# Finer progress counting on the expert down-projection semaphore, and the waits in the scalar and vector programs that read it

A Trainium2 kernel in raw Bass, reviewed for correctness before it was run.

## The reference

~~~python
import numpy as np
import jax
import jax.numpy as jnp
def _softmax(x, axis=-1):
    return jax.nn.softmax(x, axis=axis)
def _gelu(x):
    return jax.nn.gelu(x, approximate=True)
def _silu(x):
    return jax.nn.silu(x)
def _sigmoid(x):
    return jax.nn.sigmoid(x)
def _layernorm(x, axis=-1, eps=1e-05):
    m = jnp.mean(x, axis=axis, keepdims=True)
    v = jnp.var(x, axis=axis, keepdims=True)
    return (x - m) / jnp.sqrt(v + eps)
def _scatter_add(tgt, idx, src, axis=0):
    return tgt.at[idx].add(src)
def _segment_sum(src, seg, n):
    return jax.ops.segment_sum(src, seg, n)
kernel_name = 'mk_flamingo_gated_d1_seqx_r4_c8a348'
def setup_inputs(seed: int=0):
    np.random.seed(seed)
    _w = jnp.asarray
    def _rec_inputs():
        import jax
        import jax.numpy as jnp
        _rk = jax.random.key(seed)
        x = -0.0002928 + 1 * jax.random.normal(jax.random.fold_in(_rk, 1), (4, 512, 256), jnp.float32)
        _lenS = 512 - jax.random.randint(jax.random.fold_in(_rk, 7), (4,), 0, max(1, 512 // 4) + 1, jnp.int32)
        _lenS2 = 512 - jax.random.randint(jax.random.fold_in(_rk, 8), (4,), 0, max(1, 512 // 4) + 1, jnp.int32)
        _ctx_1024P = jax.random.normal(jax.random.fold_in(_rk, 11), (4, 16, 256), jnp.float32)
        _ctx_1024c = jax.random.dirichlet(jax.random.fold_in(_rk, 511), 0.3 * jnp.ones((16,), jnp.float32), (4, 512))
        _ctx_1024t = jnp.einsum('bsk,bkd->bsd', _ctx_1024c, _ctx_1024P)
        _ctx_1024t = _ctx_1024t * jax.lax.rsqrt(jnp.mean(jnp.square(_ctx_1024t)) + 1e-12) * 0.953939
        ctx_1024 = -1.39393e-06 + 0.999914 * (_ctx_1024t + 0.3 * jax.random.normal(jax.random.fold_in(_rk, 611), (4, 512, 256), jnp.float32))
        _g = jax.random.normal(jax.random.fold_in(_rk, 9001), (2, 1), jnp.float32)
        _g = jnp.sign(_g) * jnp.maximum(jnp.abs(_g), 1.0) + (_g == 0) * 1.0
        g_xattn = _g[0]
        g_ffn = _g[1]
        return (x, ctx_1024, g_xattn, g_ffn)
    x, ctx_1024, g_xattn, g_ffn = _rec_inputs()
    def _L0_xattn_setup():
        import jax, jax.numpy as jnp
        import numpy as np
        B, L, DIM = (2, 512, 256)
        H, DH, W = (16, 64, 64)
        ROPE_BASE = 10000.0
        def _rope(x):
            l, d = (x.shape[1], x.shape[3])
            freqs = 1.0 / ROPE_BASE ** (jnp.arange(0, d, 2, dtype=jnp.float32) / d)
            ang = jnp.arange(l, dtype=jnp.float32)[:, None] * freqs[None, :]
            cos = jnp.cos(ang)[None, :, None, :].astype(x.dtype)
            sin = jnp.sin(ang)[None, :, None, :].astype(x.dtype)
            xe, xo = (x[..., 0::2], x[..., 1::2])
            ye = xe * cos - xo * sin
            yo = xe * sin + xo * cos
            return jnp.stack([ye, yo], axis=-1).reshape(x.shape)
        key = jax.random.key(seed)
        ks = jax.random.split(key, 7)
        sh = (B, L, DIM)
        return {'q': jax.random.normal(ks[0], sh, jnp.float32), 'k': jax.random.normal(ks[1], sh, jnp.float32), 'v': jax.random.normal(ks[2], sh, jnp.float32), 'wq': jax.random.normal(ks[3], (H * DH, DIM), jnp.float32) * 0.02, 'wk': jax.random.normal(ks[4], (H * DH, DIM), jnp.float32) * 0.02, 'wv': jax.random.normal(ks[5], (H * DH, DIM), jnp.float32) * 0.02, 'wo': jax.random.normal(ks[6], (DIM, H * DH), jnp.float32) * 0.02}
    _L0_xattn_all = _L0_xattn_setup()
    _L0_xattn_in = {k: v for k, v in _L0_xattn_all.items() if k in ('wq', 'wk', 'wv', 'wo')}
    del _L0_xattn_all
    def _L0_ffn_setup():
        import jax, jax.numpy as jnp
        import numpy as np
        H_DIM, E_DIM = (256, 128)
        N_SHARED, N_ROUTED, TOP_K = (2, 16, 4)
        B, S = (4, 512)
        key = jax.random.key(seed)
        ks = jax.random.split(key, 6)
        sc = 1.0 / np.sqrt(H_DIM)
        ec = 1.0 / np.sqrt(E_DIM)
        return {'x': jax.random.normal(ks[0], (B, S, H_DIM), dtype=jnp.float32), 'shared_up': jax.random.uniform(ks[1], (N_SHARED, E_DIM, H_DIM), jnp.float32, -sc, sc), 'shared_down': jax.random.uniform(ks[2], (N_SHARED, H_DIM, E_DIM), jnp.float32, -ec, ec), 'routed_up': jax.random.uniform(ks[3], (N_ROUTED, E_DIM, H_DIM), jnp.float32, -sc, sc), 'routed_down': jax.random.uniform(ks[4], (N_ROUTED, H_DIM, E_DIM), jnp.float32, -ec, ec), 'router_w': jax.random.uniform(ks[5], (N_ROUTED, H_DIM), jnp.float32, -sc, sc)}
    _L0_ffn_all = _L0_ffn_setup()
    _L0_ffn_in = {k: v for k, v in _L0_ffn_all.items() if k in ('shared_up', 'shared_down', 'routed_up', 'routed_down', 'router_w')}
    del _L0_ffn_all
    return {'x': x, 'ctx_1024': ctx_1024, 'g_xattn': g_xattn, 'g_ffn': g_ffn, 'L0_xattn_wq': _L0_xattn_in['wq'], 'L0_xattn_wk': _L0_xattn_in['wk'], 'L0_xattn_wv': _L0_xattn_in['wv'], 'L0_xattn_wo': _L0_xattn_in['wo'], 'L0_ffn_shared_up': _L0_ffn_in['shared_up'], 'L0_ffn_shared_down': _L0_ffn_in['shared_down'], 'L0_ffn_routed_up': _L0_ffn_in['routed_up'], 'L0_ffn_routed_down': _L0_ffn_in['routed_down'], 'L0_ffn_router_w': _L0_ffn_in['router_w']}
def reference(x, ctx_1024, g_xattn, g_ffn, L0_xattn_wq, L0_xattn_wk, L0_xattn_wv, L0_xattn_wo, L0_ffn_shared_up, L0_ffn_shared_down, L0_ffn_routed_up, L0_ffn_routed_down, L0_ffn_router_w):
    import jax
    import jax.numpy as jnp
    def _L0_xattn_ref(q, k, v, wq, wk, wv, wo):
        import jax, jax.numpy as jnp
        import numpy as np
        B, L, DIM = (2, 512, 256)
        H, DH, W = (16, 64, 64)
        ROPE_BASE = 10000.0
        def _rope(x):
            l, d = (x.shape[1], x.shape[3])
            freqs = 1.0 / ROPE_BASE ** (jnp.arange(0, d, 2, dtype=jnp.float32) / d)
            ang = jnp.arange(l, dtype=jnp.float32)[:, None] * freqs[None, :]
            cos = jnp.cos(ang)[None, :, None, :].astype(x.dtype)
            sin = jnp.sin(ang)[None, :, None, :].astype(x.dtype)
            xe, xo = (x[..., 0::2], x[..., 1::2])
            ye = xe * cos - xo * sin
            yo = xe * sin + xo * cos
            return jnp.stack([ye, yo], axis=-1).reshape(x.shape)
        b, l, _ = q.shape
        qh = (q @ wq.T).reshape(b, l, H, DH)
        kh = (k @ wk.T).reshape(b, l, H, DH)
        vh = (v @ wv.T).reshape(b, l, H, DH).transpose(0, 2, 1, 3)
        qh = _rope(qh).transpose(0, 2, 1, 3)
        kh = _rope(kh).transpose(0, 2, 1, 3)
        scores = jnp.einsum('bhqd,bhkd->bhqk', qh, kh) * DH ** (-0.5)
        i = jnp.arange(l)[:, None]
        j = jnp.arange(l)[None, :]
        window_mask = (j <= i) & (j >= i - W)
        scores = jnp.where(window_mask, scores, -1e+30)
        probs = jax.nn.softmax(scores, axis=-1)
        out = jnp.einsum('bhqk,bhkd->bhqd', probs, vh)
        out = out.transpose(0, 2, 1, 3).reshape(b, l, H * DH)
        return out @ wo.T
    def _L0_ffn_ref(x, shared_up, shared_down, routed_up, routed_down, router_w):
        import jax, jax.numpy as jnp
        import numpy as np
        H_DIM, E_DIM = (256, 128)
        N_SHARED, N_ROUTED, TOP_K = (2, 16, 4)
        B, S = (4, 512)
        b, s, h = x.shape
        xt = x.reshape(-1, h)
        up_s = jnp.einsum('th,seh->tse', xt, shared_up)
        shared = jnp.einsum('tse,she->th', jax.nn.gelu(up_s, approximate=False), shared_down)
        probs = jax.nn.softmax(xt @ router_w.T, axis=-1)
        topk_p, topk_i = jax.lax.top_k(probs, TOP_K)
        gate = jnp.zeros_like(probs).at[jnp.arange(xt.shape[0])[:, None], topk_i].add(topk_p)
        up_r = jnp.einsum('th,reh->tre', xt, routed_up)
        act = jax.nn.gelu(up_r, approximate=False) * gate[:, :, None]
        routed = jnp.einsum('tre,rhe->th', act, routed_down)
        return (shared + routed).reshape(b, s, h)
    x = x + jnp.tanh(g_xattn[0]) * _L0_xattn_ref(_layernorm(x, axis=-1), ctx_1024, ctx_1024, L0_xattn_wq, L0_xattn_wk, L0_xattn_wv, L0_xattn_wo)
    x = x + jnp.tanh(g_ffn[0]) * _L0_ffn_ref(_layernorm(x, axis=-1), L0_ffn_shared_up, L0_ffn_shared_down, L0_ffn_routed_up, L0_ffn_routed_down, L0_ffn_router_w)
    return x
_drawn_inputs = setup_inputs
def setup_inputs(seed=0):
    import zlib
    import numpy as np
    out = dict(_drawn_inputs(seed))
    spreads = {}
    factors = {'L0_xattn_wq': 8.0, 'L0_xattn_wk': 8.0}
    for name, (base, spread) in spreads.items():
        noise = np.random.default_rng([zlib.crc32(name.encode()), seed]).standard_normal(out[name].shape)
        drawn = base * np.exp(spread * noise) if base else spread * noise
        out[name] = jnp.asarray(drawn.astype(out[name].dtype))
    for name, factor in factors.items():
        out[name] = (out[name] * factor).astype(out[name].dtype)
    return out
~~~

## The kernel before

This version passed the check below.

Parts that the change does not touch are left out, as marked.

~~~python
from contextlib import ExitStack
import numpy as np
from concourse import mybir
F32 = mybir.dt.float32
F32R = mybir.dt.float32r
ALU = mybir.AluOpType
ACT = mybir.ActivationFunctionType
AX_X = mybir.AxisListType.X
P = 128
B, L, D = 4, 512, 256
H, DH, W = 16, 64, 64
QUAD = 32
ROPE_BASE = 10000.0
KC = D // P
TT = L // P
G = 4
GD = G * DH
GROUPS = H // G
UNITS = B * GROUPS
CHUNKS = UNITS * G
NS, NR, TOPK = 2, 16, 4
NE = NS + NR
SENT = 8 - TOPK
EPS = 1e-5
SCALE = float(DH) ** -0.5
MASKED = -1e30
PIECE = KC * D
WPIECES = 4 * GROUPS
RAW = 4
WARM_UP = 3
BUFS = 4
ORDER = [("k", 0), ("v", 0), ("q", 0), ("k", 1), ("q", 1), ("v", 1), ("q", 2), ("k", 2), ("v", 2), ("y", 0),
         ("q", 3), ("k", 3), ("v", 3), ("y", 1), ("y", 2), ("y", 3)]
PIECE_OF = {name: i for i, name in enumerate(ORDER)}
LO_ON_V = (0, 1, 2, 4, 6, 7, 8, 10, 12, 14, 16, 18, 20)
OPENED = 5
CLOSING = 61
WEIGHT_STEPS = {5: 9, 6: 10, 7: 11, 8: 12, 9: 13, 11: 14, 13: 15, 41: 16, 45: 17, 49: 18, 51: 19, 53: 20, 55: 21}
PRELOADED = 4
# ... lines 40 to 42 left out
def build(nc, x_d, ctx_d, gx_d, gf_d, w_d, e_d, rw_d, cos_d, sin_d, mask_d, ident_d, out_d):
    with ExitStack() as ctx:
        def sb(name, shape, dt=F32):
            return ctx.enter_context(nc.sbuf_tensor(name, shape, dt))
        def sem(name):
            return ctx.enter_context(nc.semaphore(name))
        x = sb("x", [P, B, TT, D])
        wh = sb("wh", [P, NE, PIECE], F32R)
        wl = sb("wl", [P, NE, PIECE], F32R)
        raw = sb("raw", [P, RAW, PIECE])
        xTh = [sb(f"xTh{i}", [P, KC, L], F32R) for i in range(2)]
# ... lines 54 to 104 left out
        gT_d = nc.dram_tensor("gate_scratch", (B, NR, L), F32).ap()
        ring = [ctx.enter_context(nc.psum_tensor(f"ring{i}", [P, 2, L], F32)) for i in range(2)]
        psS = [ctx.enter_context(nc.psum_tensor(f"psS{i}", [P, TT, P], F32)) for i in range(2)]
        psT = ctx.enter_context(nc.psum_tensor("psT", [P, TT, P], F32))
        psO = ctx.enter_context(nc.psum_tensor("psO", [P, L], F32))
# ... lines 110 to 143 left out
        up_pe, f_gelu, f_mul = sem("up_pe"), sem("f_gelu"), sem("f_mul")
        f_hi, f_lo, down_pe = sem("f_hi"), sem("f_lo"), sem("down_pe")
        z_out, out_done = sem("z_out"), sem("out_done")
        def slot(i):
            return i if i < NE else i - NE
        def expert_piece(e):
            return WPIECES + e
# ... lines 151 to 180 left out
        transposed = {2 * p + 3: 2 * p for p in range(CHUNKS // 2)}
        experts = [(b, e) for b in range(B) for e in range(NE)]
        N = len(experts)
        after = {n: [] for n in range(N + 2)}
        for e in range(NS + PRELOADED, NE):
            after[e - PRELOADED].append(("w", expert_piece(e)))
        for b in range(B - 1):
            for e, kind in ((4, "stat"), (6, "norm_a"), (7, "norm_b"), (9, "xT"), (10, "r"), (11, "rexp"),
                            (12, "pick_a"), (13, "pick_b"), (15, "gT")):
                in_part = kind in ("stat", "norm_a", "norm_b", "xT")
                after[b * NE + e].append((kind, b + 1 + (B if in_part else 0)))
            after[b * NE + 15] += [("spread", 4 * (b + 1) + quarter) for quarter in range(4)]
        for b in range(B):
            after[b * NE + NE + 1].append(("z", b))
        in_ring = ("xT", "q", "k", "v", "y", "r", "gT")
        opening = [("k", 0), ("v", 0), ("q", 0), ("k", 1), ("q", 1), ("v", 1), ("q", 2)]
# ... lines 197 to 236 left out
        def wait_slot_free(eng, i):
            if i >= NE:
                kind, g = ORDER[slot(i)]
                eng.wait_ge(y_pe if kind == "y" else v_pe, (B - 1) * GROUPS + g + 1)
# ... lines 241 to 251 left out
        def _(sp):
# ... lines 253 to 303 left out
            def do(job):
                kind, n = job
                if kind == "w" and n + RAW < WPIECES + NE:
                    load_piece(n + RAW)
                elif kind == "q" and n % GROUPS == 0 and n // GROUPS + 1 < B:
# ... lines 309 to 348 left out
                pool.tensor_tensor(qT[:, n % 2, :, :], qT[:, n % 2, :, :], part,
                                   ALU.add).then_inc(qk_rot[0], 1)
            def rotate_pair(i, n, pair):
                part = swap[:, i, pair, :]
                dst = (qT, kT)[i][:, n % 2, pair, W * i:W * i + L]
                pool.wait_ge(qk_swap[i], rotated("qk"[i], n, pair))
                link(pool.tensor_tensor(part, part, sin[:, :], ALU.mult))
                pool.wait_ge(qk_mul[i], rotated("qk"[i], n, pair))
                pool.tensor_tensor(dst, dst, part, ALU.add).then_inc(qk_rot[i], 1)
            def divide(c):
                pool.wait_ge(s_inv, c + 1)
                pool.tensor_tensor(prob[:, c % BUFS, :, :], prob[:, c % BUFS, :, :],
                                   rinv[:, c % BUFS, :].unsqueeze(2).to_broadcast([P, TT, P]),
                                   ALU.mult).then_inc(s_norm, 1)
            def do(job):
                kind, n = job
                if kind == "w" and n not in LO_ON_V:
                    pool.wait_ge(w_hi, n + 1)
                    pool.tensor_tensor(wl[:, slot(n), :], raw[:, n % RAW, :],
                                       wh[:, slot(n), :].bitcast(F32),
                                       ALU.subtract).then_inc(w_lo_p, 1)
                elif kind == "ctx":
                    pool.wait_ge(c_hi, n + 2)
                    pool.tensor_tensor(xTl[1][:, :, :], craw[:, :, :], xTh[1][:, :, :].bitcast(F32),
                                       ALU.subtract).then_inc(c_lo, 1)
                elif kind == "stat":
                    pool.wait_ge(ln_stat, n + 1)
                    if n:
                        pool.wait_ge(ln_norm, n)
                    power = pool.tensor_tensor(rstd[:, :], vare[:, :], mhalf[:, :], ALU.pow)
                    if n == 0:
                        power.then_inc(ln_rstd, 1)
                        return
                    link(power)
                    pool.tensor_tensor(shift[:, :], nmean[:, :], rstd[:, :], ALU.mult).then_inc(ln_rstd, 1)
            do(("stat", 0))
            pool.wait_ge(ln_norm, 1)
            do(("w", 3))
            pool.wait_ge(in_rope, 32)
            rotate_pair(1, 0, 0)
            rotate_pair(1, 0, 1)
            rotate_pair(0, 0, 0)
            rotate_pair(0, 0, 1)
            do(("w", 5))
            divide(0)
            rotate_pair(1, 1, 0)
            divide(1)
            rotate_pair(0, 1, 0)
            rotate_pair(0, 1, 1)
            divide(2)
            rotate_pair(1, 1, 1)
            divide(3)
            for c, jobs in steps:
                u, k = divmod(c, G)
                if k == 1 and u + 1 < UNITS:
                    rotate_q(u + 1)
                if k == 2 and u + 1 < UNITS:
                    rotate_pair(1, u + 1, 0)
                divide(c - 1)
                if k == 2 and u + 1 < UNITS:
                    rotate_pair(1, u + 1, 1)
                for job in jobs:
                    do(job)
            for c in range(CLOSING - 1, CHUNKS):
                divide(c)
            for n in range(2, N + 2):
                for job in after[n]:
                    do(job)
        @block.scalar
        def _(act):
            def round_bank_pair(dst, job, ready, done):
                act.wait_ge(ready, job[1] + 1)
                two = banks(job)
                if job in ring_at:
                    act.activation(dst[:, :, :], both_banks(job)[:, :, :], ACT.Copy).then_inc(done, 1)
                else:
                    act.activation(dst[:, 0, :], two[0], ACT.Copy)
                    act.activation(dst[:, 1, :], two[1], ACT.Copy).then_inc(done, 1)
            def gelu(n):
                act.wait_ge(up_pe, n + 1)
                if n >= 2:
                    act.wait_ge(f_lo, n - 1)
                act.activation(act_g[:, n % 2, :], ring[0][:, n % 2, :],
                               ACT.Gelu).then_inc(f_gelu, 1)
            def round_gated(n):
                b, e = experts[n]
                if e < NS:
                    act.wait_ge(f_gelu, n + 1)
                else:
                    act.wait_ge(f_mul, b * NR + e - NS + 1)
                if n < NS:
                    act.wait_ge(v_pe, UNITS)
                elif n < NS + 2:
                    act.wait_ge(y_pe, UNITS)
                else:
                    act.wait_ge(down_pe, 2 * (n - 1))
                src = act_g if e < NS else act_f
                act.activation(gated_parts(n)[0], src[:, n % 2, :], ACT.Copy).then_inc(f_hi, 1)
            def expert(n):
                if 1 <= n <= N:
                    round_gated(n - 1)
                if n < N:
                    gelu(n)
            def do(job):
                kind, n = job
                if kind == "w":
                    act.wait_ge(in_raw[n % RAW], 16 * (n // RAW + 1))
                    wait_slot_free(act, n)
                    act.activation(wh[:, slot(n), :], raw[:, n % RAW, :], ACT.Copy).then_inc(w_hi, 1)
                elif kind == "ctx" and n == 0:
                    for kc in range(KC):
                        act.wait_ge(in_ctx0[kc], 16)
                        act.activation(xTh[1][:, kc, :], craw[:, kc, :], ACT.Copy).then_inc(c_hi, 1)
                elif kind == "ctx":
                    act.wait_ge(in_ctx, 16 * n)
                    act.wait_ge(v_pe, GROUPS * n)
                    act.activation(xTh[1][:, :, :], craw[:, :, :], ACT.Copy).then_inc(c_hi, 1)
                elif kind == "xT":
                    round_bank_pair(xTh[side(n)], job, xT_pe, xT_hi)
                elif kind == "v":
                    act.wait_ge(v_pe, n + 1)
                    if n >= 2:
                        act.wait_ge(oT_pe, 2 * (n - 1))
                        act.wait_ge(v_in[n % 2], 32 * (fillings(n) - 1))
                    act.activation(v_al[:, n % 2, :, :].rearrange("p t d -> p (t d)"),
                                   both_banks(job)[:, :, :].rearrange("p a n -> p (a n)"),
                                   ACT.Copy).then_inc(v_out, 1)
                elif kind == "expert":
                    expert(n)
                elif kind == "rexp":
                    act.wait_ge(r_sub, n + 1)
                    act.activation(lexp[:, :, :], lex[:, :, :], ACT.Exp).then_inc(r_exp, 1)
                elif kind in ("norm_a", "norm_b"):
                    normalise(n, kind)
            def normalise(j, kind):
                act.wait_ge(ln_rstd, j + 1)
                act.wait_ge(xT_pe, j)
                for t in range(TT // 2) if kind == "norm_a" else range(TT // 2, TT):
                    last = act.activation(xn[:, t, :], x[:, j % B, t, :], ACT.Identity,
                                          bias=shift[:, t:t + 1], scale=rstd[:, t:t + 1])
                if kind == "norm_b":
                    last.then_inc(ln_norm, 1)
            def softmax_numerator(c):
                act.wait_ge(s_max, c + 1)
                if c >= BUFS:
                    act.wait_ge(p_pe, c - BUFS + 1)
                for t in range(TT):
                    last = act.activation(prob[:, c % BUFS, t, :], sneg[c % BUFS][:, t, :], ACT.Exp,
                                          bias=nmax[:, c % 4, t:t + 1], scale=-1.0,
                                          accum_out=rsum[:, c % 4, t:t + 1])
                last.then_inc(s_exp, 1)
            def copy_transposed(c):
                act.wait_ge(p_pe, c + 1)
                if c >= 4:
                    act.wait_ge(oT_pe, c // 2 - 1)
                act.activation(pT[:, c % 4, :, :], psT[:, :, :], ACT.Copy).then_inc(p_out, 1)
            def round_att(p):
                act.wait_ge(oT_pe, p + 1)
                if p >= 2:
                    act.wait_ge(y_pe, p // 2)
                act.activation(oTh[:, p % 2, :], psO[:, :], ACT.Copy).then_inc(oT_hi, 1)
            for job in (("w", 0), ("ctx", 0), ("w", 1), ("w", 2), ("w", 3), ("xT", 0), ("w", 4), ("w", 5),
                        ("v", 0), ("w", 6)):
                do(job)
            act.wait_ge(in_const, consts)
            act.activation(tg[:, :], gates_in[:, :], ACT.Tanh).then_inc(tg_done, 1)
            act.activation(rw_parts[:, :, 0, :], rw[:, :, :], ACT.Copy).then_inc(rw_hi, 1)
            softmax_numerator(0)
            softmax_numerator(1)
            do(("w", 7))
            do(("v", 1))
            copy_transposed(0)
            copy_transposed(1)
            softmax_numerator(2)
            softmax_numerator(3)
            do(("w", 8))
            round_att(0)
            softmax_numerator(4)
            for c, jobs in steps:
                if c in transposed:
                    copy_transposed(transposed[c])
                if c in attended:
                    round_att(attended[c])
                softmax_numerator(c)
                if c in transposed:
                    copy_transposed(transposed[c] + 1)
                for job in jobs:
                    do(job)
            copy_transposed(58)
            softmax_numerator(61)
            copy_transposed(59)
# ... lines 540 to 562 left out
        def _(dve):
# ... lines 564 to 625 left out
                dve.wait_ge(r_pe, b + 1)
                link(dve.tensor_copy(lex[:, :, :], by_parts[:, :, 0, :]))
                link(dve.tensor_tensor(lex[:, :, :], lex[:, :, :], by_parts[:, :, 1, :], ALU.add))
                link(dve.tensor_reduce(lmax[:, :], lex[:, :, :], AX_X, ALU.max))
                dve.tensor_tensor(lex[:, :, :], lex[:, :, :],
                                  lmax[:, :].unsqueeze(2).to_broadcast([P, TT, NR]),
                                  ALU.subtract).then_inc(r_sub, 1)
            def pick_a(b):
                dve.wait_ge(r_exp, b + 1)
                link(dve.tensor_reduce(lsum[:, :], lexp[:, :, :], AX_X, ALU.add))
                link(dve.reciprocal(linv[:, :], lsum[:, :]))
                if b == 0:
                    dve.wait_ge(pool_init, 1)
                link(dve.tensor_tensor(pr[:, :, 0:NR], lexp[:, :, :],
                                       linv[:, :].unsqueeze(2).to_broadcast([P, TT, NR]), ALU.mult))
                for t in range(TT):
                    last = dve.max(top[:, t, :], pr[:, t, 0:NR])
                link(last)
            def pick_b(b):
                link(dve.memset(top[:, :, TOPK:8], -1.0))
                for t in range(TT):
                    last = dve.match_replace(rep[:, t, :], top[:, t, :], pr[:, t, :], -2.0)
                link(last)
                if b:
                    dve.wait_ge(gT_pe, b)
                dve.scalar_tensor_tensor(gate[:, :, :], rep[:, :, 0:NR], -1.5, pr[:, :, 0:NR],
                                         ALU.is_lt, ALU.mult).then_inc(r_gate, 1)
            def gated(n):
                b, e = experts[n]
                r = e - NS
                dve.wait_ge(f_gelu, n + 1)
                dve.wait_ge(gate_in[r], 16 * (b + 1))
                if b == 0 and r == 0:
                    dve.wait_ge(p_pe, CHUNKS)
                dve.wait_ge(f_hi, n - 1)
                dve.tensor_tensor(act_f[:, n % 2, :], act_g[:, n % 2, :], gate_bc[:, r, :],
                                  ALU.mult).then_inc(f_mul, 1)
            def rest_gated(n):
                b, e = experts[n]
                dve.wait_ge(f_hi, n + 1)
                hi, lo = gated_parts(n)
                src = act_g if e < NS else act_f
                dve.tensor_tensor(lo, src[:, n % 2, :], hi.bitcast(F32),
                                  ALU.subtract).then_inc(f_lo, 1)
            def expert(n):
                if 1 <= n <= N:
                    rest_gated(n - 1)
                if n < N and experts[n][1] >= NS:
                    gated(n)
            def do(job):
                kind, n = job
                if kind == "w" and n in LO_ON_V:
                    dve.wait_ge(w_hi, n + 1)
                    dve.tensor_tensor(wl[:, slot(n), :], raw[:, n % RAW, :],
                                      wh[:, slot(n), :].bitcast(F32), ALU.subtract
                                      ).then_inc(w_lo_v, 1)
                elif kind == "ctx" and n == 0:
                    for kc in range(KC):
                        dve.wait_ge(c_hi, kc + 1)
                        dve.tensor_tensor(xTl[1][:, kc, :], craw[:, kc, :], xTh[1][:, kc, :].bitcast(F32),
                                          ALU.subtract).then_inc(c_lo, 1)
                elif kind == "stat":
                    statistics(n)
                elif (kind, n) == ("norm", 0):
                    normalise_first()
                elif kind == "xT":
                    rest_bank_pair(xTl[side(n)], xTh[side(n)], job, xT_hi, xT_lo)
                elif kind in "qk":
                    rotate(job)
                elif kind == "y":
                    b = n // GROUPS
                    dve.wait_ge(y_pe, n + 1)
                    if n:
                        dve.wait_ge(y_out, n)
                    else:
                        dve.wait_ge(tg_done, 1)
                    dve.scalar_tensor_tensor(x[:, b, :, :].rearrange("p t d -> p (t d)"),
                                             both_banks(job)[:, :, :].rearrange("p a n -> p (a n)"),
                                             tg[:, 0:1], x[:, b, :, :].rearrange("p t d -> p (t d)"),
                                             ALU.mult, ALU.add).then_inc(y_out, 1)
                elif kind == "r":
                    router(n)
                elif kind == "pick_a":
                    pick_a(n)
                elif kind == "pick_b":
                    pick_b(n)
                elif kind == "gT":
                    dve.wait_ge(gT_pe, n + 1)
                    if n:
                        dve.wait_ge(gT_dram, 16 * n)
                    dve.tensor_copy(gT, banks(job)[0][0:NR, :]).then_inc(gT_out, 1)
                elif kind == "expert":
                    expert(n)
                elif kind == "z":
                    for t in range(TT):
                        dve.wait_ge(down_pe, 2 * NE * (n + 1) - 1 + t // 2)
                        dve.scalar_tensor_tensor(x[:, n, t, :], sums(n, t // 2)[:, t % 2 * D:t % 2 * D + D],
                                                 tg[:, 1:2], x[:, n, t, :],
                                                 ALU.mult, ALU.add).then_inc(z_out, 1)
            def score_max(c):
                dve.wait_ge(s_pe, c + 1)
                if c == 0:
                    dve.wait_ge(in_const, consts)
                if c >= BUFS:
                    dve.wait_ge(s_exp, c - BUFS + 1)
                for t in range(TT):
                    last = dve.tensor_tensor_reduce(sneg[c % BUFS][:, t, :], psS[c % 2][:, t, :],
                                                    mask[:, min(t, 1), :], -SCALE, -MASKED * 1e3,
                                                    ALU.add, ALU.min, nmax[:, c % 4, t:t + 1])
                last.then_inc(s_max, 1)
            def invert(c):
                dve.wait_ge(s_exp, c + 1)
                if c >= BUFS:
                    dve.wait_ge(s_norm, c - BUFS + 1)
                dve.reciprocal(rinv[:, c % BUFS, :], rsum[:, c % BUFS, :]).then_inc(s_inv, 1)
            def rest_att(p):
                dve.wait_ge(oT_hi, p + 1)
                dve.tensor_tensor(oTl[:, p % 2, :], psO[:, :], oTh[:, p % 2, :].bitcast(F32),
                                  ALU.subtract).then_inc(oT_lo, 1)
            for job in (("w", 0), ("ctx", 0), ("stat", 0), ("w", 1), ("w", 2), ("norm", 0)):
                do(job)
            rotate(("k", 0), 0)
            do(("xT", 0))
            rotate(("k", 0), 1)
            do(("w", 4))
            rotate(("q", 0))
            rotate(("k", 1), 0)
            score_max(0)
            score_max(1)
            rotate(("k", 1), 1)
            invert(0)
            rotate(("q", 1))
            invert(1)
            do(("w", 6))
            score_max(2)
            score_max(3)
            invert(2)
            do(("w", 7))
            invert(3)
            rest_att(0)
            score_max(4)
            score_max(5)
            rotate(("q", 2))
            do(("w", 8))
            for c, jobs in steps:
                if c == G + 3:
                    dve.wait_ge(rw_hi, 1)
                    dve.tensor_tensor(rw_parts[:, :, 1, :], rw[:, :, :],
                                      rw_parts[:, :, 0, :].bitcast(F32), ALU.subtract).then_inc(rw_lo, 1)
                if c % 2 == 0:
                    score_max(c)
                    score_max(c + 1)
                invert(c - 1)
                if c in attended:
                    rest_att(attended[c])
                for job in jobs:
                    do(job)
            invert(60)
            router(0)
            score_max(62)
            score_max(63)
            invert(61)
            rest_att(29)
            pick_a(0)
            pick_b(0)
            invert(62)
            invert(63)
            do(("y", UNITS - 2))
            do(("gT", 0))
            rest_att(30)
            expert(1)
            rest_gated(1)
            rest_att(31)
            gated(2)
            for job in after[2]:
                do(job)
            expert(3)
            do(("y", UNITS - 1))
            for job in after[3]:
                do(job)
            for n in range(4, N + 2):
                expert(n)
                for job in after[n]:
                    do(job)
        @block.tensor
        def _(pe):
            def product(out, stationary, moving, start=True, stop=True, check=False):
                n = len(stationary)
                for i, (s, m) in enumerate(zip(stationary, moving)):
                    for j, (a, b) in enumerate(products(s, m)):
                        last = pe.matmul(out, a, b, start=start and i == 0 and j == 0,
                                         stop=stop and i == n - 1 and j == 2,
                                         skip_group_check=check)
                return last
            def weights(i):
                pe.wait_ge(w_hi, i + 1)
                wait_w_lo(pe, i)
            def cols(i, a, n):
                return wh[:, slot(i), a:a + n], wl[:, slot(i), a:a + n]
            def keep_warm(count):
                bank = psS[0][:, :, :].rearrange("p t c -> p (t c)")
                for _ in range(count):
                    pe.matmul(bank, idle[:, 0:P], idle[:, :],
                              start=True, stop=True)
            def claim(job):
                if job == last_y:
                    pe.wait_ge(*released(ring_jobs[-1]))
                elif job in ring_at:
                    at = ring_jobs.index(job)
                    if at >= 2:
                        pe.wait_ge(*released(ring_jobs[at - 2]))
                elif job[0] == "xT" and job[1]:
                    pe.wait_ge(p_out, CHUNKS)
                    pe.wait_ge(oT_lo, CHUNKS // 2)
                    if job[1] > B + 1:
                        pe.wait_ge(gT_out, job[1] - B)
                elif job[0] == "r":
                    pe.wait_ge(xT_lo, B + job[1] + 1)
                elif job == ("gT", 0):
                    pe.wait_ge(s_max, CHUNKS)
                elif job[0] == "gT":
                    pe.wait_ge(r_sub, job[1] + 1)
            def up(n):
                b, e = experts[n]
                i = expert_piece(e)
                if b == 0:
                    weights(i)
                if n < 2:
                    pe.wait_ge(*released(("r", 0)))
                else:
                    pe.wait_ge(f_gelu, n - 1)
                if e == 0:
                    pe.wait_ge(xT_lo, B + b + 1)
                X = side(B + b)
                product(ring[0][:, n % 2, :], [cols(i, kc * P, P) for kc in range(KC)],
                        [(xTh[X][:, kc, :], xTl[X][:, kc, :]) for kc in range(KC)]
                        ).then_inc(up_pe, 1)
            def down(n):
                b, e = experts[n]
                i = expert_piece(e)
                pe.wait_ge(f_lo, n + 1)
                if e == 0:
                    if b >= 2:
                        pe.wait_ge(z_out, TT * (b - 1))
                    elif b:
                        pe.wait_ge(*released(last_y))
                    else:
                        pe.wait_ge(s_max, CHUNKS)
                        pe.wait_ge(gT_out, 1)
                hi, lo = gated_parts(n)
                for t in range(TT):
                    half, at = t // 2, (t % 2) * D
                    last = product(sums(b, half)[:, at:at + D],
                                   [(hi[:, t * P:(t + 1) * P], lo[:, t * P:(t + 1) * P])],
                                   [cols(i, D, D)], start=(e == 0 and t % 2 == 0), stop=(e == NE - 1),
                                   check=True)
                    if t % 2:
                        last.then_inc(down_pe, 1)
            def expert(n):
                if n < N - 1:
                    up(n)
                if n == N - 2:
                    up(n + 1)
                if n >= 4:
                    down(n - 2)
            def do(job):
                kind, n = job
                if kind not in in_ring:
                    return
                claim(job)
                two = banks(job)
                if kind == "xT":
                    if n == 0:
                        pe.wait_ge(in_ident, 16)
                    pe.wait_ge(ln_norm, n + 1)
                    for kc in range(KC):
                        for t in range(TT):
                            last = pe.transpose(two[kc][:, t * P:(t + 1) * P],
                                                xn[:, t, kc * P:(kc + 1) * P], ident[:, :])
                    last.then_inc(xT_pe, 1)
                elif kind in "qk":
                    b, g = divmod(n, GROUPS)
                    i = PIECE_OF[kind, g]
                    weights(i)
                    if kind == "q":
                        pe.wait_ge(xT_lo, b + 1)
                    elif n:
                        pe.wait_ge(c_lo, b + 2)
                    X = 0 if kind == "q" else 1
                    for half in range(2):
                        for kc in range(KC):
                            if (kind, n, half) == ("k", 0, 0):
                                pe.wait_ge(c_lo, kc + 1)
                            last = product(two[half], [cols(i, kc * D + half * P, P)],
                                           [(xTh[X][:, kc, :], xTl[X][:, kc, :])],
                                           start=kc == 0, stop=kc == KC - 1)
                        if n == 0 or half:
                            last.then_inc(qk_pe["qk".index(kind)], 1)
                elif kind == "v":
                    b, g = divmod(n, GROUPS)
                    i = PIECE_OF["v", g]
                    weights(i)
                    pe.wait_ge(c_lo, b + 2)
                    for t in range(TT):
                        last = product(two[t // 2][:, (t % 2) * GD:(t % 2 + 1) * GD],
                                       [(xTh[1][:, kc, t * P:(t + 1) * P],
                                         xTl[1][:, kc, t * P:(t + 1) * P]) for kc in range(KC)],
                                       [cols(i, kc * D, D) for kc in range(KC)])
                    last.then_inc(v_pe, 1)
                elif kind == "y":
                    i = PIECE_OF["y", n % GROUPS]
                    weights(i)
                    pe.wait_ge(oT_lo, 2 * (n + 1))
                    for t in range(TT):
                        last = product(two[t // 2][:, (t % 2) * D:(t % 2 + 1) * D],
                                       [(oTh[:, j, t * P:(t + 1) * P], oTl[:, j, t * P:(t + 1) * P])
                                        for j in range(2)],
                                       [cols(i, j * D, D) for j in range(2)])
                    last.then_inc(y_pe, 1)
                elif kind == "r":
                    pe.wait_ge(rw_lo, 1)
                    pe.wait_ge(xT_lo, B + n + 1)
                    X = side(B + n)
                    for t in range(TT):
                        for kc in range(KC):
                            for part in (xTh[X], xTl[X]):
                                last = pe.matmul(two[0][:, t * 2 * NR:(t + 1) * 2 * NR],
                                                 part[:, kc, t * P:(t + 1) * P],
                                                 rw_parts[:, kc, :, :].rearrange("p a e -> p (a e)"),
                                                 start=kc == 0 and part is xTh[X],
                                                 stop=kc == KC - 1 and part is xTl[X])
                    last.then_inc(r_pe, 1)
                elif kind == "gT":
                    pe.wait_ge(r_gate, n + 1)
                    for t in range(TT):
                        last = pe.transpose(two[0][0:NR, t * P:(t + 1) * P], gate[:, t, :], ident[:, :])
                    last.then_inc(gT_pe, 1)
            def scores(c):
                u, h = divmod(c, G)
                pe.wait_ge(qk_rot[0], joined("q", u, h // 2))
                pe.wait_ge(qk_rot[1], joined("k", u, h // 2))
                if c:
                    pe.wait_ge(s_max, c)
                for blk in range(L // W):
                    t, e = divmod(blk, 2)
                    for odd in range(2):
                        rows = slice(odd * DH, odd * DH + DH)
                        last = pe.matmul(psS[odd][e * W:(e + 1) * W, t, :],
                                         qT[rows, u % 2, h // 2, blk * W:(blk + 1) * W],
                                         kT[rows, u % 2, h // 2, blk * W:(blk + 2) * W],
                                         start=True, stop=True)
                        if blk == L // W - 1:
                            last.then_inc(s_pe, 1)
# ... lines 979 to 1057 left out
_OUT = ((B, L, D), "float32")
# ... lines 1059 to 1071 left out
def kernel(x, ctx_1024, g_xattn, g_ffn, L0_xattn_wq, L0_xattn_wk, L0_xattn_wv, L0_xattn_wo,
# ... lines 1073 to 1086 left out
    w = np.stack([by_kind[kind][g] for kind, g in ORDER])
    up = np.concatenate([a(L0_ffn_shared_up), a(L0_ffn_routed_up)]).reshape(NE, P, KC, P)
    up = up.transpose(0, 3, 2, 1).reshape(NE, P, D)
    down = np.concatenate([a(L0_ffn_shared_down), a(L0_ffn_routed_down)]).transpose(0, 2, 1)
    e = np.concatenate([up, down], 2)
# ... lines 1092 to 1097 left out
    args = [nc.dram_tensor(k, v.shape, F32, kind="ExternalInput").ap() for k, v in arrays.items()]
    args.append(nc.dram_tensor("out", (B, P, TT, D), F32, kind="ExternalOutput").ap())
# ... lines 1100 to 1103 left out
~~~

## The change

The down projection of each expert now reports every one of its four token tiles on `down_pe`, where it used to report each pair of tiles. The scalar engine's wait before it overwrites a gated operand, and the vector engine's wait before it folds a batch's sums into `x`, are restated in units of `TT` counts per expert. The final fold still waits for both tiles of a PSUM bank, so it never reads a bank that TensorE is still writing.

~~~diff
--- before.py
+++ after.py
@@ -440,9 +440,9 @@
                     act.wait_ge(v_pe, UNITS)
                 elif n < NS + 2:
                     act.wait_ge(y_pe, UNITS)
                 else:
-                    act.wait_ge(down_pe, 2 * (n - 1))
+                    act.wait_ge(down_pe, TT * (n - 1))
                 src = act_g if e < NS else act_f
                 act.activation(gated_parts(n)[0], src[:, n % 2, :], ACT.Copy).then_inc(f_hi, 1)
             def expert(n):
                 if 1 <= n <= N:
@@ -717,9 +717,9 @@
                 elif kind == "expert":
                     expert(n)
                 elif kind == "z":
                     for t in range(TT):
-                        dve.wait_ge(down_pe, 2 * NE * (n + 1) - 1 + t // 2)
+                        dve.wait_ge(down_pe, TT * (NE * (n + 1) - 1) + t // 2 * 2 + 2)
                         dve.scalar_tensor_tensor(x[:, n, t, :], sums(n, t // 2)[:, t % 2 * D:t % 2 * D + D],
                                                  tg[:, 1:2], x[:, n, t, :],
                                                  ALU.mult, ALU.add).then_inc(z_out, 1)
             def score_max(c):
@@ -878,10 +878,9 @@
                     last = product(sums(b, half)[:, at:at + D],
                                    [(hi[:, t * P:(t + 1) * P], lo[:, t * P:(t + 1) * P])],
                                    [cols(i, D, D)], start=(e == 0 and t % 2 == 0), stop=(e == NE - 1),
                                    check=True)
-                    if t % 2:
-                        last.then_inc(down_pe, 1)
+                    last.then_inc(down_pe, 1)
             def expert(n):
                 if n < N - 1:
                     up(n)
                 if n == N - 2:
~~~

## The check

The check is the build for the chip, then a run in the instruction-level simulator with its race detector on. The run must end, and the outputs must be finite and agree with the reference within bounds. The ways it can end:

A. it passes
B. a data race: two accesses to the same memory (SBUF, PSUM or DRAM) that nothing orders, a PSUM bank conflict among them
C. a semaphore race: a wait that different increments can meet, or an increment or clear that is not ordered with a wait and can change what the wait sees
D. deadlock or hang: instructions wait on each other for ever, whether the build finds the cycle, the simulator stops, or the run times out
E. NaN or inf turns up in an output or on the way
F. wrong values: finite, but they differ from the reference by more than the check allows
G. a read of memory that was never written or still holds another tile's data, or an access out of bounds
H. the build refuses the kernel: no space, an operand or instruction that the hardware rules do not allow, or a check of the builder such as low-precision accumulation
I. the chip stops the program with an error

## The review, before the run

**Increments.** `last.then_inc(down_pe, 1)` now stands directly in `for t in range(TT)`, and `TT = L // P = 4`. Each `down(n)` therefore adds 4 where it added 2. Over 72 experts the total is 288, up from 144. Every increment sits on the third matmul of a `product`, on TensorE alone. Matmuls complete in program order, as the Trainium skill's TensorE page states. Count 4k+j is thus always tile j-1 of expert k, and no other increment can meet a given wait. Calls for the first experts in omitted lines go through the same function, so they count the same way.

**Wait 1, `round_gated`.** For n >= 4 it is `act.wait_ge(down_pe, TT * (n - 1))`. At n = 4 the value is 12, which means downs 0, 1 and 2 are complete. At n = 71 it is 280, which means downs 0 to 70 less one, that is 0 to 69. The old `2 * (n - 1)` meant the same set. A two-slot gated buffer needs `down(n-2)` finished before it is overwritten, and that is what is guaranteed. The cases n < 4 wait on `v_pe` and `y_pe`, which are unchanged. The low half is written by `rest_gated` after `f_hi >= n + 1`, so it inherits the order.

**Wait 2, job `z`.** The value is `TT * (NE * (n + 1) - 1) + t // 2 * 2 + 2`.
- Batch 0: the base is 4 * 17 = 68. Tiles 0 and 1 wait for 70, and tiles 2 and 3 wait for 72.
- Batch 3: the base is 4 * 71 = 284. The waits are 286 and 288, and 288 is exactly the total, so the wait can be met.
- Count 70 is tile 1 of the last expert, the second and last tile in `sums(0, 0)`. Count 72 is tile 3, the last in `sums(0, 1)`.

**PSUM bank conflict.** This is the place that deserves the least trust. Had tile 0 waited only for its own count (69), VectorE would read the bank while TensorE still wrote tile 1 into its other columns. The expression `t // 2 * 2 + 2` rounds up to the pair, so a bank is read only after both of its tiles. While VectorE reads half 0, TensorE writes half 1, which is a different `sums` region as before.

**Reuse of the sums banks.** The next batch's `down` with `e == 0` waits on `z_out >= TT * (b - 1)` for b >= 2. `z_out` still gets one increment per tile, four per batch. Batch 2 waits for 4, which is batch 0 folded. The waits for b = 0 and b = 1 are untouched.

**Other readers of `down_pe`.** A stale wait in old units would pass early. The data that `down` consumes is the gated pair and the expert weights. The gated pair is guarded by wait 1. Expert weights are not replaced after loading, since pieces WPIECES and up are the last ones. What `down` produces is the sums, guarded by wait 2. Every dependency that needs this semaphore is visible and converted. Only an unseen extra wait could break it.

**Deadlock.** The `expert(n)` order on TensorE is `up(n)`, then `down(n-2)`. ACT's `round_gated(n)` needs `down(n-2)`, which needs `f_lo >= n - 1`, which comes from `round_gated(n-2)`. The cycle structure is the same as in the passing version. Each new threshold falls on the same physical matmul as the old one.

**Semaphore range.** The final value of 288 is larger than before. Nothing in the code suggests a limit there, and waits in the hundreds are ordinary for counters that DMAs raise by 16.

**Accumulation and numerics.** `start=(e == 0 and t % 2 == 0)` still clears each bank once, and tile 1 overwrites clear bits. Operands, layouts and dtypes are unchanged. No buffer is added.

Chances: A 94%, B 2%, C 1%, D 1%, E 0.3%, F 1%, G 0.2%, H 0.3%, I 0.2%.

Forecast: A

## The result

The version passed the check. It also gave the right result on a Trainium2 chip.

## An earlier try

An earlier version of this change failed with a data race:

~~~text
PsumBankConflict: PSUM bank conflict (core 0): DVE READ(psS0) and the earlier PE WRITE(psS0) both use PSUM bank 4, partitions 0-31, and nothing orders them: the earlier instruction is PE instruction #2854 and engine DVE is only synchronized with PE instructions through #2851. Two engines may not access one 2048-byte PSUM bank within the same 32-partition quadrant at the same time, reads included and whether or not their bytes overlap (here partitions 0-127 on PE and 0-127 on DVE): the bank is one single-ported RAM per partition and the hardware does not arbitrate. On trn2 the NEFF runs to completion and NRT reports TRAINIUM_NC_ERROR_TYPE_PSUM_COLLISION (NRT_EXEC_COMPLETED_WITH_ERR, code 1004), a colliding read can return corrupted data and a colliding Activation or DVE write is mostly dropped; measured for every pairing of a PE write, an Activation read or write and a DVE read or write in one block, clean across quadrants and across banks. Order the two with a semaphore wait, or put them on different banks. (neuron-cc's scheduler fences such pairs, in a pass concourse does not run; Tile serializes the accesses to each PSUM bank.)
[cut]
~~~

From that version to this one:

~~~diff
--- before.py
+++ after.py
@@ -712,19 +712,19 @@
                 elif kind == "gT":
                     dve.wait_ge(gT_pe, n + 1)
                     if n:
                         dve.wait_ge(gT_dram, 16 * n)
                     dve.tensor_copy(gT, banks(job)[0][0:NR, :]).then_inc(gT_out, 1)
                 elif kind == "expert":
                     expert(n)
                 elif kind == "z":
                     for t in range(TT):
-                        dve.wait_ge(down_pe, TT * (NE * (n + 1) - 1) + t + 1)
+                        dve.wait_ge(down_pe, TT * (NE * (n + 1) - 1) + t // 2 * 2 + 2)
                         dve.scalar_tensor_tensor(x[:, n, t, :], sums(n, t // 2)[:, t % 2 * D:t % 2 * D + D],
                                                  tg[:, 1:2], x[:, n, t, :],
                                                  ALU.mult, ALU.add).then_inc(z_out, 1)
             def score_max(c):
                 dve.wait_ge(s_pe, c + 1)
                 if c == 0:
                     dve.wait_ge(in_const, consts)
                 if c >= BUFS:
                     dve.wait_ge(s_exp, c - BUFS + 1)
~~~

## Which parts matter

Each of these was run through the same check:

- the change without its part at lines 444 to 444 (from `act.wait_ge(down_pe, 2 * (n - 1))`) of the kernel before: failed with a data race ("RaceCondition: Single-core race (core 0) / WRITE(oTh) without proper synchronization with prior op READ(oTh) which is PE instruction #2552, but this WRITE is only synchronized with PE instructions through #2550. / Prior Instruction I-6962 :  PE Matmult out=[dt.float32@psS0_set:[[512, 128], [1, 256]]] in=[dt.float32r@wl_set+256:[[9216, 128], [1, 256]], dt.float32r@oTh_set:[[1024, 128], [1, 128]]] start_tensor_calc=False stop_tensor_calc=False tile_size=(128, 128) tile_position=(0, 0) ")
- the change without its part at lines 721 to 721 (from `dve.wait_ge(down_pe, 2 * NE * (n + 1) - 1 + t // 2)`) of the kernel before: failed with a data race ("PsumBankConflict: PSUM bank conflict (core 0): DVE READ(psS0) and the earlier PE WRITE(psS0) both use PSUM bank 4, partitions 0-31, and nothing orders them: the earlier instruction is PE instruction #2854 and engine DVE is only synchronized with PE instructions through #2842. Two engines may not access one 2048-byte PSUM bank within the same 32-partition quadrant at the same time, reads included and whether or not their bytes overlap (here partitions 0-127 on PE and 0-127 on DVE): the bank is one single-ported RAM per partition and the hardware does not ")
- the change without its part at lines 882 to 883 (from `if t % 2:`) of the kernel before: deadlocked ("DeadlockException: Deadlock detected! / simulate(): machine quiescent with 40 timeline(s) still parked — deadlock: /   core 0 I-1717: parked on SemWait { wait: SyncWait { sync_type: semaphore, id: 186, ant_name: Some("down_pe"), wait_mode: sem_ge_imm, wait_value: Some(12), wait_reg: None }, receive_overhead_ns: 8 }")

## Why

**Same physical matmuls, new unit.** `last.then_inc(down_pe, 1)` now runs on every trip of `for t in range(TT)`, so an expert adds 4 instead of 2. Both readers in view were restated to match. Each new threshold falls on the same matmul as the old one, so the passing order is kept.

**Gated operand reuse.** `act.wait_ge(down_pe, TT * (n - 1))` holds `round_gated(n)` until experts 0 to n-2 are done, as `2 * (n - 1)` did when an expert gave 2.
- With the old line left in, the run raced: an unordered WRITE(oTh) against PE read #2552, with order only through #2550.
- The numbers fit `round_gated(4)`. At n = 4 the old value 6 is met by tile 1 of expert 1, which says nothing about `down(2)`.
- ACT's best knowledge is then `gelu(4)`, which waits for `up(4)`. On TensorE `down(2)` follows directly. If #2550 ends `up(4)`, #2552 is the second matmul of tile 0 of `down(2)`. The printed read is `oTh` at offset 0 with the low weights, which agrees. `gated_parts` is left out, so this is inferred.

**The fold into `x`.** `TT * (NE * (n + 1) - 1) + t // 2 * 2 + 2` rounds up to the tile pair that shares a PSUM bank. For batch 0 it gives 70, 70, 72, 72; for batch 3 it gives 286, 286, 288, 288, and 288 is the total.
- The earlier try used `+ t + 1`, so tile 0 waited for 69. It failed with a bank conflict on `psS0`: the PE write was #2854 and DVE was ordered only through #2851. Three instructions is one `product` call of `down`, so the write fits the last matmul of tile 1.
- The two tiles occupy different columns. That does not help, because the conflict is per bank and quadrant, as the Trainium skill's PSUM page says.
- With the old wait left in, the same write #2854 conflicted, ordered only through #2842. The wait itself is worth little there: 35 for batch 0 is met inside expert 8. `rest_gated(18)`, through `f_hi` and `round_gated(18)`, still orders DVE behind `down(16)`. From there `up(19)` is 6 matmuls and tiles 0 and 1 of `down(17)` are 6 more, which matches the gap of 12.

**The increment.** With `if t % 2:` kept and the new waits in place, the run deadlocked on `down_pe` at 12.
- In code order the waiter is `round_gated(4)` on ACT, whose threshold is 4 * 3 = 12.
- The holder is TensorE's `down(4)`, which comes after `down(3)`. At 2 per expert the count is 8 after `down(3)`.
- `down(4)` waits for `f_lo >= 5`, which `rest_gated(4)` gives only after `f_hi` from `round_gated(4)`. So ACT waits for TensorE, and TensorE waits for ACT through DVE.

All three edits therefore depend on each other.

**Not settled.** The bodies of `sums` and `gated_parts` and TensorE's outer loop are left out, so the trip numbers rest on counting that fits the printed instruction numbers. Whether counting every tile makes anything faster is not shown. As the waits stand, no `down_pe` threshold in view falls on an odd count.

## On a chip

The result states that this version also gave the right result on a Trainium2 chip, so its right values there do not rest on the simulator pass alone. A right result on the chip does not by itself show that every access is ordered; that evidence is the race detector's. By the PSUM skill page, a bank collision on the chip lets the program run to completion with status 1004 and can return wrong data, so an under-synchronised fold would not be guaranteed to show as a crash or a hang. Timing on the chip is not shown.

## The review in hindsight

The forecast was right. The deciding step was the remark on the bank: "Had tile 0 waited only for its own count (69), VectorE would read the bank while TensorE still wrote tile 1 into its other columns." That is the earlier try's wait and its failure, and the review closed it by showing that `t // 2 * 2 + 2` rounds up to the pair.

Converting both waits with real numbers at the first and last trip (12 and 280; 70, 72, 286 and 288) also covered what the runs with one part left out broke: a wait in old units passes early and races, and with old increments the wait for 12 is never met, because TensorE stops at `down(4)` first.

Two statements were thinner than the rest. That the halves lie in different banks was taken over from the passing version, since `sums` is not printed. The line on semaphore range cites no code for "waits in the hundreds"; the pass shows that 288 is accepted.

## What to carry to other kernels

When the unit of a semaphore changes, list every increment and every wait on it and convert them together: here a wait left in old units raced, and an increment left in old units deadlocked. Work out each threshold at the first and the last trip, and name the exact instruction it falls on. When a reader drains PSUM, round the wait up to the last write into that bank before the read, even if the reader needs only some of its columns, and check that the next write into the bank waits for the read. Finer counting does not by itself make a finer wait safe.
